# A change to a kernel

A Trainium2 kernel in raw Bass. Each change is traced through the code before it is run; then its result is given, and at the end why.

## The inputs

From the reference program:

~~~python
kernel_name = 'mk_conv_preact_d4_conv_nchw64_2818c5'
~~~

The reference program's inputs, by name, type and shape:

~~~text
x: float32 [8, 64, 96, 96]
L0_conv_W_qkv: float32 [384, 64]
L0_conv_W_out: float32 [64, 128]
L0_conv_b_out: float32 [64]
L0_conv_gamma: float32 [64]
L0_conv_beta: float32 [64]
L1_conv_W_off: float32 [128, 64, 3, 3]
L1_conv_W_conv: float32 [64, 64, 3, 3]
L1_conv_b_conv: float32 [64]
L2_conv_weight: float32 [64, 64, 3, 3]
L2_conv_bias: float32 [64]
L3_conv_weight: float32 [64, 64, 3, 3]
L3_conv_bias: float32 [64]
L3_conv_cm_weight: float32 [27, 72, 3, 3]
L3_conv_cm_bias: float32 [27]
~~~

## The kernel

This version passes the check below. Parts that the changes do not touch are left out, as marked.

~~~python
from contextlib import ExitStack
import concourse.bass as bass
from concourse import mybir
ALU = mybir.AluOpType
ACT = mybir.ActivationFunctionType
AX = mybir.AxisListType
F32 = mybir.dt.float32
I32 = mybir.dt.int32
C = 64
HW = 96
TOK = HW * HW
PAD1 = HW + 2
PAD2 = HW + 4
CHUNK = 1024
NCHUNK = TOK // CHUNK
TILES = TOK // 128
ROWS = 4
RT = HW // ROWS
PAIRS = RT // 2
RN = ROWS * HW
KK = 9
R = 2
DROWS = 8
DN = DROWS * HW
STEP_W = HW + 2 * R - 1
GROUPS = TILES // 2
STEPS = 4
GN = 256
NG = 4
# ... lines 30 to 36 left out
PIECES = PAD2 * PAD2 // CUT
LAST_GROUPS = 4
PART_TILES = (0, 6, 18, 36, 54, 72)
PARTS = len(PART_TILES) - 1
# ... lines 41 to 55 stand in the diff
SUM_PLACES = ((0,), (), (), (1,), (), (), (2,), (), (3,), (), (), ())
COSINE_PLACES = ((), (0,), (), (), (1,), (), (), (2,), (), (3,), (), ())
OFFSET_PLACES = {True: (((0, 0), (0, 1)), ((0, 2),), ((0, 3),), ((1, 0),), ((1, 1),), ((1, 2),), ((1, 3),),
# ... lines 59 to 69 left out
FAR_BITS = 1
assert R == 2
class Chain:
    def __init__(self, engine, sem):
        self.engine, self.sem, self.count, self.before = engine, sem, 0, None
    def after(self):
        if self.before is not None:
            self.engine.wait_ge(*self.before)
            self.before = None
        return self.engine
    def own(self, instruction):
        instruction.then_inc(self.sem, 1)
        self.count += 1
        self.before = (self.sem, self.count)
        return self.before
    def named(self, instruction, sem, value):
        instruction.then_inc(sem, 1)
        self.before = (sem, value)
        return self.before
    def at(self, earlier):
        self.engine.wait_ge(*earlier)
        return self.engine
    def restart(self):
        if self.before is not None:
            self.after()
            self.engine.sem_inc(self.sem, 1)
            self.count += 1
        if self.count:
            self.engine.sem_clear(self.sem)
        self.count = 0
def build(nc, x, Wqkv, Wout, b_out, gamma, beta, Woff, Wconv, b_conv, W2, b2, W3, b3, Wcm, bcm, out):
# ... lines 101 to 104 left out
    with ExitStack() as ctx:
        def sb(name, shape, dt=F32):
            return ctx.enter_context(nc.sbuf_tensor(name, shape, dt))
        def dram(name, shape):
            return nc.dram_tensor(name, shape, F32, kind="Internal").ap()
        def sem(name):
# ... lines 111 to 120 left out
        R1 = sb("region1", [128, PAD2 * PAD2])
        R2 = sb("region2", [128, PAD1 * PAD1])
        T = sb("work", [128, 12 * DN + (DROWS + 2 * R) * STEP_W])
        ident = sb("ident", [128, 128])
# ... lines 125 to 136 left out
        wcm = sb("wcm", [128, KK, 64])
        wcs = sb("wcs", [128, 3, 64])
# ... lines 139 to 149 stand in the diff
        m_bd = sb("m_bd", [128, 2, 128])
        t1_sb = sb("t1_sb", [128, 2, C])
# ... lines 152 to 154 left out
        zero = sb("zero", [128, 2 * C])
        taps = sb("taps", [128, 2 * R + 3])
# ... lines 157 to 160 left out
        W = sb("weighted_corners", [128, 4, KK * C])
        VT = sb("sampled_by_channel", [128, 2, 5, GN])
        res = sb("res", [128, GN])
        ob = sb("ob", [128, GN])
        V = W[:, 0:2]
        ps = ctx.enter_context(nc.psum_tensor("ps", [128, 8, 512], F32))
        gathered = [sem(f"gathered{i}") for i in range(NG)]
        setup_dma, setup_pool, setup_v, setup_pe, setup_s = map(sem, (
            "setup_dma", "setup_pool", "setup_v", "setup_pe", "setup_s"))
        dve_own, act_own = sem("dve_own"), sem("act_own")
        setup_stored = sem("setup_stored")
        x_loaded = [sem(f"x_loaded{i}") for i in range(3)]
        gn_in, gn_avg, gn_var, gn_sd, gn_ready = map(sem, ("gn_in", "gn_avg", "gn_var", "gn_sd", "gn_ready"))
        staged, k_mm, k_sub, k_exp, k_norm, q_mm, q_max, q_exp, q_tr, q_cp = map(sem, (
            "staged", "k_mm", "k_sub", "k_exp", "k_norm", "q_mm", "q_max", "q_exp", "q_tr", "q_cp"))
# ... lines 176 to 184 stand in the diff
        n_copied, n_squared, n_tr, tab_cp, borders, cst_zeroed = map(sem, (
            "n_copied", "n_squared", "n_tr", "tab_cp", "borders", "cst_zeroed"))
        dots_loaded, norm_floor, norm_root, cos_made, cos_stored = map(sem, (
            "dots_loaded", "norm_floor", "norm_root", "cos_made", "cos_stored"))
        tab_put = (sem("tab_put0"), sem("tab_put1"))
        cos_put = (sem("cos_put0"), sem("cos_put1"))
        prods, cos_mm, cos_cp = map(sem, ("prods", "cos_mm", "cos_cp"))
        cs_loaded = (sem("cs_loaded0"), sem("cs_loaded1"))
        om_mm, om_cp, om_tr, om_tcp = map(sem, ("om_mm", "om_cp", "om_tr", "om_tcp"))
        meta_made, meta_put = map(sem, ("meta_made", "meta_put"))
        meta_loaded = (sem("meta_loaded0"), sem("meta_loaded1"))
        gather_may_start = sem("gather_may_start")
        weighted, transposed, vt_copied, proj_done, group_added, res_loaded, out_stored = map(sem, (
            "weighted", "transposed", "vt_copied", "proj_done", "group_added", "res_loaded", "out_stored"))
        x_flat1, x_flat2 = R1[:, 0:TOK], R2[:, 0:TOK]
        pad2_1 = R1[:, :].rearrange("p (h w) -> p h w", w=PAD2)
        pad1_2 = R2[:, :].rearrange("p (h w) -> p h w", w=PAD1)
        xs = T[:, 0:CHUNK]
        ek = T[:, CHUNK:3 * CHUNK]
# ... lines 204 to 215 stand in the diff
        cst = [T[:, cst_0 + i * cst_n:cst_0 + (i + 1) * cst_n].rearrange("p (h w) -> p h w", w=PAD2) for i in range(2)]
        omt = [T[:, cst_0 + 2 * cst_n + i * RN:cst_0 + 2 * cst_n + (i + 1) * RN] for i in range(2)]
        sums = T[0:96, 0:PAD1 * HW].rearrange("p (h w) -> p h w", w=HW)
        nst = [T[:, i * RN:(i + 1) * RN] for i in range(2)]
# ... lines 220 to 230 left out
        def rows(v):
            return v.rearrange("p (h w) -> p h w", w=HW)
        def setup():
# ... lines 234 to 276 left out
            with nc.Block(no_gpsimd_drain=True) as block:
                @block.sync
                def _(sp):
                    for dst, src in loads:
                        sp.dma_start(dst, src).then_inc(setup_dma, 16)
                @block.gpsimd
                def _(pool):
                    chain = Chain(pool, setup_pool)
                    def band(m, size, value, width=128):
                        chain.own(chain.after().memset(m, value))
                        v = m.rearrange("p (g d) -> p g d", d=size)
                        chain.own(chain.after().affine_select(out=v, in_=v, pattern=[[-size, width // size], [0, size]],
                                                              compare_op=ALU.is_ge, fill=0.0, base=0, channel_multiplier=1))
                        chain.own(chain.after().affine_select(out=v, in_=v, pattern=[[size, width // size], [0, size]],
                                                              compare_op=ALU.is_ge, fill=0.0, base=size - 1, channel_multiplier=-1))
                    band(ident[:, :], 1, 1.0)
# ... lines 293 to 300 stand in the diff
                                                 allow_small_or_imprecise_dtypes=True))
                    chain.own(chain.after().iota(kyk.rearrange("p (a b) -> p a b", a=3), pattern=[[1, 3], [0, 3]], base=-1,
# ... lines 303 to 309 stand in the diff
                        steps.append((s_offt[:, k].rearrange("p i c -> p (i c)"), 128, [
                            (woff[64 * i:64 * i + 64, :, k, 64 * i:64 * i + 64], (64 * i, 64 * i + 64, 2)) for i in range(2)]))
# ... lines 312 to 404 left out
                def _(pe):
                    pe.wait_ge(setup_pool, POOL_OPS)
                    pe.wait_ge(setup_v, 2)
                    for q, (src, cols, copies) in enumerate(steps):
# ... lines 409 to 413 left out
                        pe.matmul(ps[0:m, q % 8, 0:cols], src, ident[0:cols, 0:cols], start=True, stop=True).then_inc(setup_pe, 1)
                    pe.wait_ge(setup_v, 2 + (len(steps) + 1) // 2)
                    pe.wait_ge(setup_s, len(steps) // 2)
                    for i in range(2):
                        mm = pe.matmul(ps[0:96, 0, 64 * i:64 * i + 64], w2rep[:, i].rearrange("p r m -> p (r m)"), ident[0:C, 0:C],
                                       start=True, stop=True)
                    mm.then_inc(setup_pe, 1)
            with nc.Block(no_gpsimd_drain=True) as block:
                @block.sync
                def _(sp):
                    sp.sem_clear(range(setup_dma.num, dve_own.num + 1))
            return stores
        def cosine_weights():
            pieces = []
            for dx in range(3):
                for i in range(2):
                    for dy in range(3):
                        pieces.append((wcs[dx * 8 + i * 4:dx * 8 + i * 4 + 4, dy, 27 * i:27 * i + 27],
                                       Wcm[:, C + 4:C + 8, dy, dx].rearrange("o c -> c o")))
                        for k in range(4):
                            r = 24 + k * 6 + dx * 2 + i
                            pieces.append((wcs[r:r + 1, dy, 27 * i:27 * i + 27],
                                           Wcm[:, C + 3 - k:C + 4 - k, dy, dx].rearrange("o c -> c o")))
# ... lines 437 to 448 stand in the diff
                x1p = x1_dram[bass.ds(p * 128, 128), :]
                x3p = x3_dram[bass.ds(p * 128, 128), :]
                metap = meta_dram[bass.ds(p * 128, 128), :]
# ... lines 452 to 461 left out
            def _(sp):
                def load_meta(g, slot):
                    sp.dma_start(metas[:, slot, :], meta_before[:, bass.ds((g + OWN_GROUPS) * META, META)]).then_inc(meta_loaded[slot], 16)
# ... lines 465 to 473 left out
                def store_out(g):
                    _, out_of, w = group_words(g)
                    sp.wait_ge(group_added, g + 2)
                    sp.dma_start(out_of[:, w], ob[:, :]).then_inc(out_stored, 16)
# ... lines 478 to 628 left out
            def _(v):
# ... lines 630 to 710 left out
                def steps_of(g, slot, steps, sum_on_pe=True, first=False):
                    if sample or (isinstance(g, int) and g >= OWN):
                        for s in steps:
                            weigh(g, slot, s, sum_on_pe)
                            if s == 1 and not first:
                                finish(g - 1)
# ... lines 717 to 804 left out
                steps_of(G_NORM, G_NORM % 2, (2, 3))
                v.wait_ge(x1_stored, 16)
                zero_border(pad1_2, 1, PAD1)
# ... lines 808 to 890 stand in the diff
                for j in range(4):
                    for e in range(3):
# ... lines 893 to 895 left out
                        for i in range(2):
                            im = slice(64 * i, 64 * i + 64)
                            for h in range(2):
                                of = slice(64 * h, 64 * h + 64)
                                t = 2 * q + (h + i) % 2
                                xt = R1[im, t * RN:(t + 1) * RN]
                                ins = ch.after().scalar_tensor_tensor(out=xt, in0=ps[of, 2 * (q % 2) + i, 0:RN], scalar=c_conv[im], in1=xt,
# ... lines 903 to 1016 left out
            def _(act):
# ... lines 1018 to 1032 left out
                def steps_of(g, steps):
                    if sample or (isinstance(g, int) and g >= OWN):
                        for s in steps:
                            if s is not None:
                                turned(g, s)
# ... lines 1038 to 1048 left out
                with act.Fori(0, NCHUNK) as c:
# ... lines 1050 to 1055 left out
                    for i in range(2):
                        act.wait_ge(q_max, c * 2 + (i + 1))
                        nc.scalar.activation(half(eq, i), bank2(i), ACT.Exp, bias=nmq[:, i:i + 1],
                                             accum_out=sumq[:, i:i + 1]).then_inc(q_exp, 1)
                    steps_of(c, (1,))
                    for i in range(2):
                        act.wait_ge(q_tr, c * 2 + (i + 1))
                        nc.scalar.copy(half(eqT, i), bank2(i)).then_inc(q_cp, 1)
                    steps_of(c, (2,))
                    act.wait_ge(y_mm, c + 1)
                    nc.scalar.activation(R1[:, bass.ds(c * CHUNK, CHUNK)], bank2(1), ACT.Identity, bias=c_out).then_inc(y_cp, 1)
# ... lines 1067 to 1069 left out
                for c in range(NCHUNK):
                    w = slice(c * CHUNK, c * CHUNK + CHUNK)
                    affine(R1[:, w], R1[:, w]).then_inc(y_scaled, 1)
                steps_of(G_NORM, (0,))
                act.wait_ge(x1_ready, NCHUNK)
                act.dma_start(x1p, x_flat2).then_inc(x1_stored, 16)
# ... lines 1076 to 1136 stand in the diff
                with act.Fori(0, 4) as j:
                    steps_of(j + G_CONV[0], range(STEPS))
                root(3)
                act.wait_ge(gn_ready, 4)
                normalize_upper(pad1_2[:, 1:1 + HW, 1:1 + HW], rows(x_flat1), xn2_ready)
                with act.Fori(0, 2) as j:
                    for e in range(12):
                        t = j * 12 + e
                        act.wait_ge(c2_sum, t + 1)
                        for r in range(3):
                            p6 = slice(32 * r, 32 * r + 6)
                            ins = nc.scalar.copy(sums[p6, bass.ds(t * ROWS + r, ROWS), :], rows(ps[p6, e % 4, 0:RN]))
                        ins.then_inc(c2_copied, 1)
# ... lines 1150 to 1193 left out
                def biased(q, e):
                    act.wait_ge(om_mm, q + 3)
                    act.wait_ge(om_tr, q + 1)
                    nc.scalar.activation(omt[e], ps[:, e, 0:RN], ACT.Identity, bias=bcm_sb[:, :]).then_inc(om_cp, 1)
                def kept(q, e):
# ... lines 1199 to 1204 left out
                    nc.scalar.copy(omT[:, bass.ds(q * 6, 6), :].rearrange("p (h a) j -> p h a j", h=2), turned_om[:, :, :, 0:54]).then_inc(om_tcp, 1)
# ... lines 1206 to 1220 left out
                offset_steps(PAIRS)
            @block.tensor
# ... lines 1223 to 1230 stand in the diff
                def group_mean(q, matrix):
                    pe.wait_ge(gn_in, q + 1)
                    pe.matmul(ps[:, 0, 0:2], matrix, st2[:, :], start=True, stop=True).then_inc(gn_avg, 1)
                def project(i):
                    for k in range(5):
                        mm = pe.matmul(ps[64 * i:64 * i + 64, 7, 0:GN], w3[:, k, :], VT[:, i, k, :], start=k == 0, stop=k == 4,
                                       tile_position=(0, 64 * i))
                    mm.then_inc(proj_done, 1)
                def turn(g, s, sum_on_pe):
                    pe.wait_ge(weighted, g * STEPS + (s + 1 + CREDIT))
                    pe.wait_ge(vt_copied, g * STEPS + (s + 1))
                    for m in range(5):
                        out_m = ps[:, 5, 128 * m:128 * m + 128] if m < 4 else ps[0:64, 6, 0:128]
                        if sum_on_pe:
                            for q in range(4):
                                mm = pe.matmul(out_m, W[:, q, 128 * m:min(128 * m + 128, KK * C)], ident[:, :],
                                               start=q == 0, stop=q == 3, is_transpose=True)
                        else:
                            mm = pe.transpose(out_m, V[:, s % 2, 128 * m:min(128 * m + 128, KK * C)], ident[:, :])
                    mm.then_inc(transposed, 1)
                    if s == STEPS - 1:
                        pe.wait_ge(group_added, g + 1)
# ... lines 1253 to 1255 left out
                def steps_of(g, steps, sum_on_pe=True):
                    if sample or (isinstance(g, int) and g >= OWN):
                        for s in steps:
                            if s is not None:
                                turn(g, s, sum_on_pe)
# ... lines 1261 to 1265 left out
                with pe.Fori(0, NCHUNK) as c:
# ... lines 1267 to 1287 left out
                    for i in range(2):
                        pe.wait_ge(q_cp, c * 2 + (i + 1))
                        pe.wait_ge(k_norm, c * 2 + (i + 1))
                        for t in range(8):
                            q = slice(128 * (8 * i + t), 128 * (8 * i + t) + 128)
                            mm = pe.matmul(ps[:, 0, 128 * i:128 * i + 128], eqT[:, q], ek[:, q], start=t == 0, stop=t == 7)
                        mm.then_inc(m_mm, 1)
                    steps_of(c, (2,))
                    pe.wait_ge(m_cp, c * 2 + 2)
                    for i in range(2):
                        mm = pe.matmul(ps[:, 0, 256 + 64 * i:320 + 64 * i], m_bd[:, i, :], wout[:, :], start=True, stop=True)
                    mm.then_inc(t1_mm, 1)
                    pe.wait_ge(t1_cp, c + 1)
                    for i in range(2):
                        mm = pe.matmul(ps[64 * i:64 * i + 64, 0, 384:448], wv[:, :], t1_sb[:, i, :], start=True, stop=True,
                                       tile_position=(0, 64 * i))
                    mm.then_inc(at_mm, 1)
                    pe.wait_ge(at_cp, c + 1)
                    for h in range(2):
                        mm = pe.matmul(ps[:, 2 + h, :], at_bd[:, :], xs[:, 512 * h:512 * h + 512], start=True, stop=True)
                    mm.then_inc(y_mm, 1)
# ... lines 1309 to 1313 left out
                def offset_bank(e, j, b):
                    out_rows = ps[:, b, 0:RN].rearrange("p (h w) -> p h w", w=HW)
                    for n, k in enumerate((4, 0, 1, 2, 3, 5, 6, 7, 8)):
                        dy, dx = k // 3 - 1, k % 3 - 1
                        top = 1 if dy < 0 and isinstance(j, int) and j == 0 and b == 0 else 0
                        bottom = ROWS - 1 if dy > 0 and isinstance(j, int) and j == 5 and b == 3 else ROWS
# ... lines 1320 to 1337 stand in the diff
                for e in range(2):
                    with pe.Fori(0, 4) as j:
# ... lines 1340 to 1342 left out
                pe.wait_ge(deformed, 13)
                pe.wait_ge(borders, 1)
                def conv_quadrants(q):
                    b = 2 * (q % 2)
                    pe.wait_ge(conv_added, q + 1)
                    for k in range(KK):
                        for i in range(2):
                            im = slice(64 * i, 64 * i + 64)
                            for h in range(2):
                                to = slice(64 * h, 64 * h + 64)
                                rhs = conv_rhs(pad1_2, 1, (2 * q + (h + i) % 2) * ROWS, k // 3 - 1, k % 3 - 1)
                                mm = pe.matmul(ps[to, b + i, 0:RN], wconv[im, k, :], rhs[im],
                                               start=k == 0, stop=k == KK - 1, tile_position=(64 * i, 64 * h))
                    mm.then_inc(conv_mm, 1)
# ... lines 1357 to 1436 left out
        def stage(p, prepare, sample, ahead=False):
# ... lines 1438 to 1475 left out
~~~

## The check

Each version is built for the chip and then run in the instruction-level simulator with its race detector on. The run must end, and the outputs must be finite and agree with the reference within bounds. A version can fail by a data race, a semaphore race, a deadlock, NaN or inf, wrong values, a read of memory that it has not written, or a refusal by the build. The simulator fills memory that was never written with NaN and refuses most reads of bytes that still belong to an earlier tile.

## Change 1, to the kernel above

~~~diff
--- before.py
+++ after.py
@@ -41,15 +41,14 @@
 CREDIT = 8
 EPS = 1e-5
 G_NORM = NCHUNK
-G_TAPS = (G_NORM + 1, G_NORM + 1 + 6)
-G_CONV = (G_TAPS[1] + 6, G_TAPS[1] + 10)
+G_TAPS = G_NORM + 1
+DTILES = 12
+G_CONV = (G_TAPS + DTILES, G_TAPS + DTILES + 4)
 G_COSINES = G_CONV[1] + 4
 G_OFFSETS = G_COSINES + 2
 assert G_OFFSETS + LAST_GROUPS == GROUPS
 OWN_GROUPS = 2
 OWN = GROUPS - OWN_GROUPS
-PLACES = {0: ((), (), (), (), (), ()),
-          1: (((0, 0),), (), ((0, 1),), ((0, 2),), ((0, 3),), ())}
 NORM_PLACES = {1: (0,), 7: (1,)}
 PART_ORDER = (2, 1, 3, 0)
 CONV_PLACES = ((0,), (1, 2), (3,))
@@ -139,11 +138,12 @@
         w3 = sb("w3", [128, 5, C])
         chan = sb("chan", [128, 6])
         bcm_sb = sb("bcm_sb", [128, 1])
-        neg_y = sb("neg_y", [128, HW])
         srcpos = sb("srcpos", [128, HW])
-        by = sb("by", [128, TILES, KK])
-        bx = sb("bx", [128, TILES, KK])
+        by = sb("by", [128, TILES, KK], mybir.dt.bfloat16)
+        bx = sb("bx", [128, TILES, KK], mybir.dt.bfloat16)
+        sides = sb("sides", [128, 2, RN])
         small = sb("small", [128, 64])
+        excess = sb("excess", [128, 2])
         bst = sb("bst", [128, RT, 6])
         st2 = sb("st2", [128, 2])
         at_bd = sb("at_bd", [128, 128])
@@ -176,9 +176,12 @@
         m_mm, m_cp, t1_mm, t1_cp, at_mm, at_cp, y_mm, y_cp = map(sem, (
             "m_mm", "m_cp", "t1_mm", "t1_cp", "at_mm", "at_cp", "y_mm", "y_cp"))
         y_scaled, x1_ready, x1_stored, xn1_ready = map(sem, ("y_scaled", "x1_ready", "x1_stored", "xn1_ready"))
-        off_mm, off_read, parts_x, hats_y, hat_used, max_tr, deformed = map(sem, (
-            "off_mm", "off_read", "parts_x", "hats_y", "hat_used", "max_tr", "deformed"))
-        steps_made, chosen_free, defaults, defaults_seen = map(sem, ("steps_made", "chosen_free", "defaults", "defaults_seen"))
+        off_mm, off_read, max_tr, deformed, steps_made = map(sem, ("off_mm", "off_read", "max_tr", "deformed", "steps_made"))
+        side_x, side_y, parts_x, parts_y = map(sem, ("side_x", "side_y", "parts_x", "parts_y"))
+        far_default, near_default, rows_default, defaults_seen, rows_seen = map(sem, (
+            "far_default", "near_default", "rows_default", "defaults_seen", "rows_seen"))
+        side_x_used, side_y_used, parts_used, far_free, near_free, rows_free = map(sem, (
+            "side_x_used", "side_y_used", "parts_used", "far_free", "near_free", "rows_free"))
         x1_back, conv_mm, conv_added = map(sem, ("x1_back", "conv_mm", "conv_added"))
         xn2_ready, c2_sum, c2_copied, c2_mm, c2_added = map(sem, ("xn2_ready", "c2_sum", "c2_copied", "c2_mm", "c2_added"))
         x3_stored, xn3_ready = sem("x3_stored"), sem("xn3_ready")
@@ -204,12 +207,14 @@
         eq = T[:, 3 * CHUNK:5 * CHUNK]
         eqT = T[:, 5 * CHUNK:7 * CHUNK]
         u_, v_ = T[:, 0:DN], T[:, DN:2 * DN]
-        cx = T[:, 2 * DN:6 * DN].rearrange("p (b n) -> p b n", b=4)
-        near_w, far_w, right_side = (T[:, q * DN:(q + 1) * DN] for q in range(2, 5))
-        hy = T[:, 6 * DN:8 * DN].rearrange("p (b n) -> p b n", b=2)
-        inner, prod, prod2, prod3 = (T[:, q * DN:(q + 1) * DN] for q in range(8, 12))
-        near_steps = [T[:, q * DN:(q + 1) * DN] for q in (8, 9)]
-        far_steps = [T[:, q * DN:(q + 1) * DN] for q in (10, 11)]
+        near_5, far_5 = (T[:, (4 + 5 * q) * RN:(9 + 5 * q) * RN].rearrange("p (a n) -> p a n", a=5) for q in range(2))
+        both_5 = T[:, 4 * RN:14 * RN].rearrange("p (q a n) -> p q a n", q=2, a=5)
+        rows_3 = T[:, 14 * RN:17 * RN].rearrange("p (a n) -> p a n", a=3)
+        weights_y = T[:, 17 * RN:20 * RN].rearrange("p (a n) -> p a n", a=3)
+        far_w, near_w = T[:, 20 * RN:21 * RN], T[:, 21 * RN:22 * RN]
+        rows_other = T[:, 22 * RN:24 * RN].rearrange("p (a n) -> p a n", a=2)
+        far_scratch = [T[:, 22 * RN + 256 * q:22 * RN + 256 * q + 2 * HW] for q in range(3)]
+        right_side, lower_side = sides[:, 0], sides[:, 1]
         steps_x = T[:, 12 * DN:].rearrange("p (h w) -> p h w", w=STEP_W)
         omT = T[:, 0:TILES * 54].rearrange("p (t j) -> p t j", j=54)
         cst_n, cst_0 = (2 * ROWS + 2) * PAD2, TILES * 54
@@ -293,8 +298,6 @@
                     band(pair_avg[:, :], 2, 0.5)
                     band(oct_avg[:, :], 8, 0.125)
                     band(head_mask[:, :], 32, 1.0)
-                    chain.own(chain.after().iota(neg_y[:, :], pattern=[[-1, HW]], base=0, channel_multiplier=0,
-                                                 allow_small_or_imprecise_dtypes=True))
                     chain.own(chain.after().iota(srcpos[:, :], pattern=[[1, HW]], base=0, channel_multiplier=0,
                                                  allow_small_or_imprecise_dtypes=True))
                     chain.own(chain.after().iota(ty, pattern=[[128, TILES]], base=0, channel_multiplier=1,
@@ -303,7 +306,7 @@
                                                  channel_multiplier=0, allow_small_or_imprecise_dtypes=True))
                     chain.own(chain.after().iota(kxk.rearrange("p (a b) -> p a b", a=3), pattern=[[0, 3], [1, 3]], base=-1,
                                                  channel_multiplier=0, allow_small_or_imprecise_dtypes=True))
-                POOL_OPS = 4 * 3 + 5
+                POOL_OPS = 4 * 3 + 4
                 def transposes():
                     steps = []
                     for k in range(KK):
@@ -437,12 +440,11 @@
             return pieces
         def program(block, p, prepare, sample, ahead):
             before = p - 1
-            tiles_groups = (1, 1) if sample else (0, 0)
             scale, shift = small[:, 0:1], small[:, 1:2]
             gm = small[:, 2:4]
             var, sd = small[:, 4:5], small[:, 5:6]
             mv, tmp1 = small[:, 6:8], small[:, 8:9]
-            mx, mxrow = small[:, 9:10], small[0:1, 10:11]
+            mxrow = small[0:1, 10:11]
             c_out, c_gamma, c_beta, c_conv, c_b2, c_b3 = (chan[:, j:j + 1] for j in range(6))
             if prepare:
                 x_of = lambda pair: xin[bass.ds(pair * 128, 128), :]
@@ -808,83 +810,110 @@
                 ch.after()
                 v.nop().then_inc(borders, 1)
                 ch.restart()
-                nx_b = neg_y[:, :].unsqueeze(1).to_broadcast([128, DROWS, HW])
-                for e in range(2):
-                    with v.Fori(0, 6) as j:
-                        t = j + 6 * e
-                        y0 = j * DROWS + 48 * e
-                        def place(at):
-                            if at == 2:
-                                v.wait_ge(max_tr, t + 1)
-                                ch.own(ch.after().tensor_reduce(mxrow, ps[0:1, 7, GN:GN + 128], AX.X, ALU.max))
-                            for gi, s in PLACES[tiles_groups[e]][at]:
-                                steps_of(j + G_TAPS[e], (j + G_TAPS[e]) % 2, (s,))
-                        ny_b = neg_y[:, bass.ds(y0, DROWS)].unsqueeze(2).to_broadcast([128, DROWS, HW])
-                        u3, v3 = rows(u_), rows(v_)
-                        around = pad2_1[:, bass.ds(y0, DROWS + 2 * R), :]
-                        ch.named(ch.after().tensor_tensor(steps_x, around[:, :, 1:], around[:, :, :PAD2 - 1], ALU.subtract), steps_made, t + 1)
-                        place(0)
-                        dst = pad1_2[:, bass.ds(y0 + 1, DROWS), 1:1 + HW]
-                        def row_weight(ia, earlier):
-                            v.wait_ge(hats_y, t * 5 + (ia + 1))
-                            to = dst if ia == 0 else rows(near_steps[ia % 2])
-                            return ch.named(ch.at(earlier).tensor_tensor(to, rows(hy[:, ia % 2]), rows(near_steps[ia % 2]), ALU.mult),
-                                            hat_used, t * 5 + (ia + 1 + 2))
-                        def accumulate(ia, earlier):
-                            ch.named(ch.at(earlier).tensor_tensor(dst, dst, rows(near_steps[ia % 2]), ALU.add), chosen_free, t * 4 + (ia + 1))
-                        ch.after()
-                        whole = weighted_row = None
-                        for ia in range(2 * R + 1):
-                            n, f = near_steps[ia % 2], far_steps[ia % 2]
-                            straight = pad2_1[:, bass.ds(y0 + ia, DROWS), R:R + HW]
-                            v.wait_ge(defaults, t * 5 + (ia + 1))
-                            v.nop().then_inc(defaults_seen, 1)
-                            f_chosen = ch.own(v.copy_predicated(rows(f), rows(right_side).bitcast(I32), steps_x[:, ia:ia + DROWS, R + 1:R + 1 + HW]))
-                            n_chosen = ch.own(v.copy_predicated(rows(n), rows(right_side).bitcast(I32), steps_x[:, ia:ia + DROWS, R:R + HW]))
-                            if ia > 0:
-                                weighted_row = row_weight(ia - 1, ch.before if sample else whole)
-                            if ia == 0:
-                                v.wait_ge(parts_x, t + 1)
-                            f_part = ch.own(ch.at(ch.before if sample else f_chosen).tensor_tensor(f, far_w, f, ALU.mult))
-                            if ia > 1:
-                                accumulate(ia - 1, ch.before if sample else weighted_row)
-                            n_part = ch.own(ch.at(ch.before if sample else n_chosen).tensor_tensor(n, near_w, n, ALU.mult))
-                            f_whole = ch.own(ch.at(ch.before if sample else f_part).tensor_tensor(rows(f), rows(f), straight, ALU.add))
-                            whole = ch.own(ch.at(f_whole).tensor_tensor(n, n, f, ALU.add))
-                            place(ia + 1)
-                        weighted_row = row_weight(2 * R, whole)
-                        accumulate(2 * R, weighted_row)
-                        ch.after()
-                        v.sem_inc(dve_own, 1)
-                        largest = v.value_load(mxrow.bitcast(I32))
-                        with v.If(largest >= FAR_BITS):
-                            v.sem_clear(dve_own)
-                            cc = Chain(v, dve_own)
-                            cc.own(cc.after().tensor_tensor(u3, u3, ny_b, ALU.subtract))
-                            cc.own(cc.after().tensor_tensor(v3, v3, nx_b, ALU.subtract))
-                            cc.own(cc.after().tensor_scalar(T[:, 0:2 * DN], T[:, 0:2 * DN], 0.0, float(HW - 1), ALU.max, ALU.min))
-                            cc.own(cc.after().tensor_copy(dst, zero[:, 0:1].unsqueeze(2).to_broadcast([128, DROWS, HW])))
+                def steps_of_rows(t):
+                    around = pad2_1[:, bass.ds(t * DROWS, DROWS + 2 * R), :]
+                    ch.named(ch.after().tensor_tensor(steps_x, around[:, :, 1:], around[:, :, :PAD2 - 1], ALU.subtract), steps_made, t + 1)
+                def from_steps(h, dx):
+                    of = steps_x[:, h * ROWS:h * ROWS + ROWS, dx:dx + HW]
+                    part, row, col = (list(d) for d in of.ap)
+                    return bass.AP(of.tensor, of.offset, [part, [row[0], 2 * R + 1], row, col])
+                def sample_beside(t, s):
+                    steps_of(t + G_TAPS, (t + G_TAPS) % 2 if isinstance(t, int) else slot_beside, (s,))
+                def half_tile(t, h, following):
+                    q = t * 2 + (h + 1)
+                    y0 = t * DROWS + h * ROWS
+                    rows5 = lambda a: a.rearrange("p a (h w) -> p a h w", w=HW)
+                    right = rows(right_side).unsqueeze(1).to_broadcast([128, 2 * R + 1, ROWS, HW])
+                    for a, dx, ready, used in ((far_5, R + 1, far_default, None), (near_5, R, near_default, side_x_used)):
+                        v.wait_ge(ready, q)
+                        if used is None:
+                            v.wait_ge(side_x, q)
+                            ch.after()
+                        v.nop().then_inc(defaults_seen, 1)
+                        ins = ch.after().copy_predicated(rows5(a), right.bitcast(I32), from_steps(h, dx))
+                        if used is None:
+                            ch.own(ins)
+                        else:
+                            ch.named(ins, used, q + 1)
+                    v.wait_ge(side_y, q)
+                    ch.after()
+                    v.nop().then_inc(defaults_seen, 1)
+                    lower = lower_side.bitcast(I32)
+                    ch.own(ch.after().copy_predicated(both_5[:, :, 0:2, :], lower.unsqueeze(1).unsqueeze(1).to_broadcast([128, 2, 2, RN]),
+                                                      both_5[:, :, 4:2:-1, :]))
+                    v.wait_ge(rows_default, q)
+                    v.nop().then_inc(defaults_seen, 1)
+                    ch.named(ch.after().copy_predicated(rows_3[:, 0:2], lower.unsqueeze(1).to_broadcast([128, 2, RN]), rows_other), side_y_used, q + 1)
+                    if h == 1 and following:
+                        steps_of_rows(t + 1)
+                    sample_beside(t, 2 * h)
+                    v.wait_ge(parts_x, q)
+                    three = lambda a: a.unsqueeze(1).to_broadcast([128, R + 1, RN])
+                    f, n = far_5[:, 0:R + 1], near_5[:, 0:R + 1]
+                    ch.own(ch.after().tensor_tensor(f, f, three(far_w), ALU.mult))
+                    ch.named(ch.after().tensor_tensor(n, n, three(near_w), ALU.mult), parts_used, q + 1)
+                    ch.own(ch.after().tensor_tensor(f, f, rows_3, ALU.add))
+                    ch.named(ch.after().tensor_tensor(n, n, f, ALU.add), far_free, q + 1)
+                    v.wait_ge(parts_y, q)
+                    ch.named(ch.after().tensor_tensor(rows_3, n, weights_y, ALU.mult), near_free, q + 1)
+                    if h == 1:
+                        v.wait_ge(max_tr, t + 1)
+                        ch.own(ch.after().tensor_reduce(mxrow, ps[0:1, 7, GN:GN + 128], AX.X, ALU.max))
+                    ch.own(ch.after().tensor_tensor(rows_3[:, 0], rows_3[:, 0], rows_3[:, 1], ALU.add))
+                    ch.named(ch.after().tensor_tensor(pad1_2[:, bass.ds(y0 + 1, ROWS), 1:1 + HW], rows(rows_3[:, 0]), rows(rows_3[:, 2]), ALU.add),
+                             rows_free, q + 1)
+                    if h == 0:
+                        sample_beside(t, 1)
+                def far_rows(cc, t, part):
+                    few = lambda a: a.rearrange("p (h w) -> p h w", w=HW)
+                    uv = slice(2 * HW * part, 2 * HW * part + 2 * HW)
+                    u3, v3 = few(u_[:, uv]), few(v_[:, uv])
+                    hr, hs, tmp = (few(a) for a in far_scratch)
+                    y0 = t * DROWS + 2 * part
+                    dst = pad1_2[:, bass.ds(y0 + 1, 2), 1:1 + HW]
+                    cc.own(cc.after().tensor_tensor(u3, u3, srcpos[:, bass.ds(y0, 2)].unsqueeze(2).to_broadcast([128, 2, HW]), ALU.add))
+                    cc.own(cc.after().tensor_tensor(v3, v3, srcpos[:, :].unsqueeze(1).to_broadcast([128, 2, HW]), ALU.add))
+                    for a in (u3, v3):
+                        cc.own(cc.after().tensor_scalar(a, a, 0.0, float(HW - 1), ALU.max, ALU.min))
+                    cc.own(cc.after().tensor_copy(dst, zero[:, 0:1].unsqueeze(2).to_broadcast([128, 2, HW])))
+                    cc.restart()
+                    with v.Fori(0, HW) as r:
+                        cc.own(cc.after().tensor_scalar(hr, u3, srcpos[:, bass.ds(r, 1)], None, ALU.subtract))
+                        cc.own(cc.after().scalar_tensor_tensor(out=hr, in0=hr, scalar=-1.0, in1=hr, op0=ALU.mult, op1=ALU.max))
+                        cc.own(cc.after().tensor_scalar(hr, hr, -1.0, 1.0, ALU.mult, ALU.add))
+                        cc.own(cc.after().tensor_scalar(hr, hr, 0.0, None, ALU.max))
+                        cc.restart()
+                        with v.Fori(0, HW) as s:
+                            cc.own(cc.after().tensor_scalar(hs, v3, srcpos[:, bass.ds(s, 1)], None, ALU.subtract))
+                            cc.own(cc.after().scalar_tensor_tensor(out=hs, in0=hs, scalar=-1.0, in1=hs, op0=ALU.mult, op1=ALU.max))
+                            cc.own(cc.after().tensor_scalar(hs, hs, -1.0, 1.0, ALU.mult, ALU.add))
+                            cc.own(cc.after().scalar_tensor_tensor(out=hs, in0=hs, scalar=0.0, in1=hr, op0=ALU.max, op1=ALU.mult))
+                            cc.own(cc.after().tensor_scalar(tmp, hs, R1[:, bass.ds((r + 2) * PAD2 + s + 2, 1)], None, ALU.mult))
+                            cc.own(cc.after().tensor_tensor(dst, dst, tmp, ALU.add))
                             cc.restart()
-                            hr, hs = rows(inner), rows(prod)
-                            tmp = rows(T[:, 2 * DN:3 * DN])
-                            with v.Fori(0, HW) as r:
-                                cc.own(cc.after().tensor_scalar(hr, u3, srcpos[:, bass.ds(r, 1)], None, ALU.subtract))
-                                cc.own(cc.after().scalar_tensor_tensor(out=hr, in0=hr, scalar=-1.0, in1=hr, op0=ALU.mult, op1=ALU.max))
-                                cc.own(cc.after().tensor_scalar(hr, hr, -1.0, 1.0, ALU.mult, ALU.add))
-                                cc.own(cc.after().tensor_scalar(hr, hr, 0.0, None, ALU.max))
-                                cc.restart()
-                                with v.Fori(0, HW) as s:
-                                    cc.own(cc.after().tensor_scalar(hs, v3, srcpos[:, bass.ds(s, 1)], None, ALU.subtract))
-                                    cc.own(cc.after().scalar_tensor_tensor(out=hs, in0=hs, scalar=-1.0, in1=hs, op0=ALU.mult, op1=ALU.max))
-                                    cc.own(cc.after().tensor_scalar(hs, hs, -1.0, 1.0, ALU.mult, ALU.add))
-                                    cc.own(cc.after().scalar_tensor_tensor(out=hs, in0=hs, scalar=0.0, in1=hr, op0=ALU.max, op1=ALU.mult))
-                                    cc.own(cc.after().tensor_scalar(tmp, hs, R1[:, bass.ds((r + 2) * PAD2 + s + 2, 1)], None, ALU.mult))
-                                    cc.own(cc.after().tensor_tensor(dst, dst, tmp, ALU.add))
-                                    cc.restart()
-                        v.nop().then_inc(deformed, 1)
-                        ch.before = None
+                def deform_tile(t, following):
+                    for h in range(2):
+                        half_tile(t, h, following)
+                    ch.after()
+                    v.sem_inc(dve_own, 1)
+                    largest = v.value_load(mxrow.bitcast(I32))
+                    with v.If(largest >= FAR_BITS):
                         v.sem_clear(dve_own)
-                        ch.count = 0
+                        cc = Chain(v, dve_own)
+                        for part in range(DROWS // 2):
+                            far_rows(cc, t, part)
+                    v.nop().then_inc(deformed, 1)
+                    ch.before = None
+                    v.sem_clear(dve_own)
+                    ch.count = 0
+                    sample_beside(t, 3)
+                    ch.restart()
+                steps_of_rows(0)
+                ch.restart()
+                with v.Fori(0, DTILES - 1) as t:
+                    slot_beside = (t + G_TAPS) % 2
+                    deform_tile(t, True)
+                deform_tile(DTILES - 1, False)
                 ch.own(v.memset(sums[:, :, :], 0.0))
                 ch.restart()
                 v.wait_ge(x1_back, 16)
@@ -1076,61 +1105,64 @@
                 root(2)
                 act.wait_ge(gn_ready, 3)
                 normalize_upper(pad2_1[:, 2:2 + HW, 2:2 + HW], rows(x_flat2), xn1_ready)
-                steps_of(G_NORM, (1, 2, 3))
-                for e in range(2):
-                    with act.Fori(0, 6) as j:
-                        t = j + 6 * e
-                        def place(at):
-                            for gi, s in PLACES[tiles_groups[e]][at]:
-                                steps_of(j + G_TAPS[e], (s,))
-                        off = ps[:, 0:4, 0:RN]
+                steps_of(G_NORM, (1, 2))
+                with act.Fori(0, DTILES) as t:
+                    for h in range(2):
+                        q = t * 2 + (h + 1)
+                        off = ps[:, 2 * h:2 * h + 2, 0:RN]
                         off_d = off.rearrange("p b (n d) -> p b n d", d=2)
-                        four = lambda a: a.rearrange("p (b n) -> p b n", b=4)
-                        act.wait_ge(off_mm, t + 1)
+                        off_v, off_u = off_d[:, :, :, 1], off_d[:, :, :, 0]
+                        two = lambda a: a.rearrange("p (b n) -> p b n", b=2)
+                        one, minus_one = taps[:, 2 * R + 1:2 * R + 2], taps[:, R + 1:R + 2]
+                        act.wait_ge(off_mm, q)
+                        act.wait_ge(side_x_used, q)
+                        ch.own((ch.after(), nc.scalar.activation(two(right_side), off_v, ACT.Relu))[1])
+                        ch.named((ch.after(), nc.scalar.activation(right_side, right_side, ACT.Abs))[1], side_x, q)
+                        act.wait_ge(side_y_used, q)
+                        ch.own((ch.after(), nc.scalar.activation(two(lower_side), off_u, ACT.Relu))[1])
+                        ch.named((ch.after(), nc.scalar.activation(lower_side, lower_side, ACT.Abs))[1], side_y, q)
+                        act.wait_ge(parts_used, q)
+                        ch.own((ch.after(), nc.scalar.activation(two(near_w), off_v, ACT.Abs))[1])
+                        ch.own((ch.after(), nc.scalar.activation(far_w, near_w, ACT.Relu, bias=minus_one))[1])
+                        ch.own(nc.scalar.activation(near_w, near_w, ACT.Relu, bias=one, scale=-1.0))
+                        ch.named((ch.after(), nc.scalar.activation(near_w, near_w, ACT.Identity, bias=one, scale=-1.0))[1], parts_x, q)
+                        def default_steps(to, dx, ready):
+                            of = steps_x[:, h * ROWS:h * ROWS + ROWS, dx:dx + HW]
+                            part, row, col = (list(d) for d in of.ap)
+                            nc.scalar.mul(to.rearrange("p a (h w) -> p a h w", w=HW),
+                                          bass.AP(of.tensor, of.offset, [part, [row[0], 2 * R + 1], row, col]), -1.0).then_inc(ready, 1)
+                        if h == 0:
+                            act.wait_ge(steps_made, t + 1)
+                        act.wait_ge(far_free, q)
+                        default_steps(far_5, R - 2, far_default)
+                        act.wait_ge(near_free, q)
+                        default_steps(near_5, R - 1, near_default)
+                        far_y, near_y, here_y = (weights_y[:, a] for a in range(3))
+                        ch.own((ch.after(), nc.scalar.activation(two(here_y), off_u, ACT.Abs))[1])
+                        ch.own((ch.after(), nc.scalar.activation(far_y, here_y, ACT.Relu, bias=minus_one))[1])
+                        ch.own(nc.scalar.activation(near_y, here_y, ACT.Abs, bias=minus_one))
+                        ch.own((ch.after(), nc.scalar.activation(near_y, near_y, ACT.Relu, bias=one, scale=-1.0))[1])
+                        ch.named(nc.scalar.activation(here_y, here_y, ACT.Relu, bias=one, scale=-1.0), parts_y, q)
+                        act.wait_ge(rows_free, q)
                         act.wait_ge(deformed, t + 1)
-                        ch.own((ch.after(), nc.scalar.copy(four(v_), off_d[:, :, :, 1]))[1])
-                        ch.own(nc.scalar.copy(four(u_), off_d[:, :, :, 0]))
-                        def look_for_far():
-                            ch.after()
-                            ch.own(nc.scalar.activation(off, off, ACT.Abs))
-                            ch.after()
-                            ch.named(nc.scalar.activation(off, off, ACT.Relu, bias=taps[:, 2 * R + 2:2 * R + 3], accum_out=mx), off_read, t + 2)
-                        def default_neighbours(ia):
-                            if ia == 0:
-                                act.wait_ge(steps_made, t + 1)
-                                act.wait_ge(chosen_free, t * 4 + 1)
-                            elif ia == 2:
-                                act.wait_ge(hat_used, t * 5 + 3)
-                            elif ia > 2:
-                                act.wait_ge(chosen_free, t * 4 + (ia - 1))
-                            nc.scalar.mul(rows(near_steps[ia % 2]), steps_x[:, ia:ia + DROWS, R - 1:R - 1 + HW], -1.0)
-                            nc.scalar.mul(rows(far_steps[ia % 2]), steps_x[:, ia:ia + DROWS, R - 2:R - 2 + HW], -1.0).then_inc(defaults, 1)
-                        ch.after()
-                        ch.own(nc.scalar.activation(right_side, v_, ACT.Relu))
-                        ch.after()
-                        ch.own(nc.scalar.activation(right_side, right_side, ACT.Abs))
-                        default_neighbours(0)
-                        ch.own(nc.scalar.activation(near_w, v_, ACT.Abs))
-                        ch.after()
-                        ch.own(nc.scalar.activation(far_w, near_w, ACT.Relu, bias=taps[:, 3:4]))
-                        ch.own(nc.scalar.activation(near_w, near_w, ACT.Relu, bias=taps[:, 5:6], scale=-1.0))
-                        ch.after()
-                        ch.named(nc.scalar.activation(near_w, near_w, ACT.Identity, bias=taps[:, 5:6], scale=-1.0), parts_x, t + 1)
-                        default_neighbours(1)
-                        for ia in range(2 * R + 1):
-                            if ia >= 2:
-                                place(ia - 2)
-                                default_neighbours(ia)
-                            act.wait_ge(hat_used, t * 5 + (ia + 1))
-                            ch.after()
-                            ch.own(nc.scalar.activation(hy[:, ia % 2], u_, ACT.Abs, bias=taps[:, ia:ia + 1]))
-                            ch.after()
-                            ch.named(nc.scalar.activation(hy[:, ia % 2], hy[:, ia % 2], ACT.Relu, bias=taps[:, 5:6], scale=-1.0), hats_y, t * 5 + (ia + 1))
-                            if ia == 0:
-                                look_for_far()
-                        for at in (3, 4, 5):
-                            place(at)
-                        ch.restart()
+                        for a in range(2 * R + 1):
+                            if a == 0:
+                                act.nop().then_inc(rows_seen, 1)
+                            to = rows_3[:, a] if a <= R else rows_other[:, 2 * R - a]
+                            ins = nc.scalar.copy(rows(to), pad2_1[:, bass.ds(t * DROWS + (h * ROWS + a), ROWS), R:R + HW])
+                        ins.then_inc(rows_default, 1)
+                        for to, of in ((v_, off_v), (u_, off_u)):
+                            ch.own((ch.after(), nc.scalar.copy(two(to[:, h * RN:h * RN + RN]), of))[1])
+                        ch.own((ch.after(), nc.scalar.activation(off, off, ACT.Abs))[1])
+                        ch.named((ch.after(), nc.scalar.activation(off, off, ACT.Relu, bias=taps[:, 2 * R + 2:2 * R + 3],
+                                                                   accum_out=excess[:, h:h + 1]))[1], off_read, q)
+                        if h == 0:
+                            steps_of(t + (G_TAPS - 1), (3,))
+                        else:
+                            steps_of(t + G_TAPS, (1,))
+                        steps_of(t + G_TAPS, (2 * h,))
+                    ch.restart()
+                steps_of(G_TAPS + DTILES - 1, (3,))
                 act.wait_ge(x1_stored, 16)
                 act.wait_ge(deformed, 13)
                 act.dma_start(x_flat1, x1p).then_inc(x1_back, 16)
@@ -1223,8 +1255,8 @@
             def _(pe):
                 own = 0 if sample else OWN
                 for s_, count in ((transposed, 2 + own * STEPS), (vt_copied, 1 + own * STEPS), (proj_done, 2 + 2 * own),
-                                  (group_added, 1 + own), (out_stored, 16 * (1 + own)), (off_read, 1), (deformed, 1),
-                                  (hat_used, 2), (chosen_free, 1), (conv_added, 2)):
+                                  (group_added, 1 + own), (out_stored, 16 * (1 + own)), (deformed, 1), (side_x_used, 1), (side_y_used, 1),
+                                  (parts_used, 1), (far_free, 1), (near_free, 1), (rows_free, 1), (conv_added, 2)):
                     pe.sem_inc(s_, count)
                 if not sample:
                     pe.sem_inc(res_loaded, 16 * OWN)
@@ -1320,18 +1352,20 @@
                         left, right = max(0, -dx), HW - max(0, dx)
                         rhs = pad2_1[:, bass.ds(j * 16 + 4 * b + (2 + dy + top), bottom - top), 2 + dx + left:2 + dx + right]
                         mm = pe.matmul(out_rows[:, top:bottom, left:right], woff[:, e, k, :], rhs, start=n == 0, stop=n == KK - 1)
-                    if b == 3:
+                    if b % 2 == 1:
                         mm.then_inc(off_mm, 1)
                 def offset_tile(e, j, following):
                     t = j + 6 * e
-                    for at in range(6):
-                        for gi, s in PLACES[tiles_groups[e]][at]:
-                            steps_of(j + G_TAPS[e], (s,))
-                        if at == 0:
-                            pe.wait_ge(off_read, t + 2)
-                            pe.matmul(ps[0:1, 7, GN:GN + 128], mx, ident[:, :], start=True, stop=True).then_inc(max_tr, 1)
-                        if at < 4 and following is not None:
-                            offset_bank(*following, at)
+                    for h in range(2):
+                        pe.wait_ge(off_read, t * 2 + (h + 1))
+                        if h == 1:
+                            for i in range(2):
+                                mm = pe.matmul(ps[0:1, 7, GN:GN + 128], excess[:, i:i + 1], ident[:, :], start=i == 0, stop=i == 1)
+                            mm.then_inc(max_tr, 1)
+                        for i in range(2):
+                            if following is not None:
+                                offset_bank(*following, 2 * h + i)
+                            steps_of(t + G_TAPS, (2 * h + i,))
                 for b in range(4):
                     offset_bank(0, 0, b)
                     steps_of(G_NORM, ((), (2,), (3,), ())[b])
~~~

### Trace

1. The diff in order.
- Constants: `G_TAPS` becomes 10, `DTILES = 12`, `G_CONV` = (22, 26), `PLACES` goes.
- SBUF: `neg_y` goes, `by`/`bx` become bf16, `sides` and `excess` arrive.
- Semaphores: about nine more, with new names.
- `T` views: `near_5`, `far_5`, `rows_3`, `weights_y`, `far_w`, `near_w`, `rows_other`, `far_scratch`.
- Setup: one iota less, `POOL_OPS` 4*3+4.
- Vector: the deform loop becomes `half_tile` twice per tile.
- Scalar: the loop follows in halves, banks 2h and 2h+1.
- Tensor: new credits, `off_mm` per two banks, `max_tr` as two accumulating matmuls in bank 7.

2. Constants and space. The old `G_CONV[0]` was 10+6+6 = 22, and 10+12 = 22. Space changes by -384 (neg_y) - 2592 (half of by and bx) + 3072 (sides) + 8 = +104 bytes, which is small. The bf16 grids probably hold integer positions near 0..96, exact in bf16; their filling lines are left out. One iota is removed and `POOL_OPS` falls by one, so `setup_pool` agrees.

3. `T` layout in RN = 384 units: u/v 0–4, near_5 4–9, far_5 9–14, rows_3 14–17, weights_y 17–20, far_w 20–21, near_w 21–22, rows_other 22–24. 24*RN = 12*DN, where `steps_x` starts. `far_scratch` ends at 22*RN+512+192 = +704, inside 768. `from_steps` reads rows up to 4+4+3 = 11 of 12 and columns up to 3+96 = 99 = `STEP_W`. No access leaves its view.

4. Are the credits right? First half, q = 1: Scalar waits for `side_x_used`, `side_y_used`, `parts_used`, `far_free`, `near_free`, `rows_free` >= 1, each seeded with 1 by Tensor; Vector raises each to q+1 = 2. For t=5, h=1, q=12: Scalar waits for 12, produced by half q=11. The last is q=24, met by half 23. `off_read` loses its seed, and Tensor now waits for t*2+h+1, i.e. 1, 2, ..., 24, matching one increment per half. `deformed` is seeded 1; tile t waits for t+1; 13 stands at the end.

5. Which reads guard each buffer? `right_side` is last read by the near `copy_predicated`, which raises `side_x_used`. `lower_side` is last read by the rows copy, raising `side_y_used`. far_w and near_w are last read at the two multiplies; the second raises `parts_used`. far_5 is last read by the add into n (`far_free`). near_5 and weights_y are last read by the multiply that raises `near_free`, and Scalar waits for `near_free` before it writes weights_y. rows_3 ends with `rows_free`. All Scalar writes sit behind the matching wait.

6. `steps_x`: Vector overwrites it for t+1 in h=1 after both predicated copies, whose waits `far_default` and `near_default` >= 2t+2 cover Scalar's reads. Scalar for tile t+1 waits for `steps_made` t+2, the value `steps_of_rows(t + 1)` reaches. For the last tile `following` is False, so nothing extra is written.

7. Could `rows_other` collide with `far_scratch`? The far branch runs before `deformed` rises, and Scalar's copies for the next tile follow `act.wait_ge(deformed, t + 1)`. u_ and v_ are also written after it. For tile t Vector reads them only after `max_tr`, which follows `off_read` 2t+2. That suspicion closes.

8. Is the arithmetic the same? near_w becomes 1 - relu(1-|v|) = min(|v|,1), far_w relu(|v|-1). Right steps are steps[2] and steps[3]; left ones are the negated steps[1] and steps[0]. These telescope from the centre correctly. Vertically, weights are relu(|u|-1), relu(1-||u|-1|), relu(1-|u|) for rows 0, 1, 2; for u>0 rows 4 and 3 replace 0 and 1 (`both_5[:, :, 4:2:-1, :]`, and `rows_other[:, 2R - a]` puts a=4 at 0 and a=3 at 1). `excess` sums nonnegative halves, so zero still means no far offset. In the far branch u + srcpos equals the old u - neg_y.

9. `excess` reuse: Scalar's h=0 of t+1 rewrites column 0. It first waits for `off_mm` 2t+3, raised by bank 1 of the following tile, which Tensor issues in h=0, before the max matmul of tile t in h=1. So `off_mm` 2t+3 does not order it. Does another wait?

10. Scalar in t+1 also waits for `deformed` t+2 ahead of its u/v copies and `excess` write. Vector raises that after `v.wait_ge(max_tr, t + 1)`, which the second max matmul increments. The write is ordered after the read, so step 9 closes there.

11. Deadlock. In tile t Scalar copies groups in the order (t-1,3), (t,0), (t,1), (t,2). Tensor turns 0,1,2,3; Vector weighs 0 and 1 in h=0, 2 in h=1, 3 after `deformed`. `off_read` of each half precedes Scalar's copies in that half, so Tensor's next banks start. Tile 0: banks 0 and 1 raise `off_mm` to 1 before G_NORM's step 2, so Scalar can finish h=0 and then copy (9,3). `max_tr` needs `off_read` 2t+2, whose waits all come from half 2t+1 or earlier, or from Scalar's copies of steps 3 and 0, already weighed. For the last tile `steps_of(G_TAPS + DTILES - 1, (3,))` supplies the missing copy. No cycle appears.

12. Bank 7. `project` writes columns 0:256; the max matmul writes 256:384 on partition 0. Does `finish(g - 1)` overlap it? Formerly Vector waited for `max_tr` before step 1 and `finish`. Now Vector calls `finish` after weighing step 1 at the end of h=0, and the max matmul follows turn 1 plus `off_read` 2t+2. Those need step 1's `weighted` and earlier `rows_free`, not `finish`. If `finish` reads bank 7, no printed semaphore orders the two. Its lines are left out. Bytes are disjoint, and Scalar's whole h=1 sequence plus turn 1 lies between, so actual overlap is unlikely. The Trainium skill's PSUM page treats same-bank, same-quadrant access at once as a collision, so this stays a possible fault.

13. The project side: step 3's project waits for `group_added`, and step 3 is weighed after the max reduce, so bank 7's reduce is ordered before project. PSUM banks 0–3 are rewritten only after `off_read` of their own half.

14. Same-engine reads: Scalar reads `pad2_1` it normalized itself, behind `steps_made`, which Vector produced by reading the same tensor. `x1_back` overwrites R1 after `deformed` 13, which follows every `rows_default`.

15. Forecast: credits, guards, arithmetic and order hold. The riskiest new access is the bank 7 max matmul beside `finish`; byte disjointness and the long Scalar work behind `off_read` 2t+2 keep them apart, though no printed semaphore does. A pass is likelier than a reported bank conflict.

Verdict before the run: it passes the check (chance of passing: 66 in 100).

### Result

The version failed with a data race.

~~~text
PsumBankConflict: PSUM bank conflict (core 0): PE WRITE(ps) and the earlier DVE READ(ps) both use PSUM bank 7, partitions 0-31, and nothing orders them: the earlier instruction is DVE instruction #1454 and engine PE is only synchronized with DVE instructions through #1453.
Prior Instruction I-9432 : DVE TensorScalarPtr wait:S[weighted]>=R[DVE_tmp_9429] out=[dt.float32@ob_set:[[256, 128], [1, 256]]] in=[dt.float32@ps_set+3584:[[4096, 128], [1, 256]], dt.float32@chan_set+5:[[6, 128], [1, 1]], dt.float32@res_set:[[256, 128], [1, 256]]] op0=AluOpType.add reverse0=False op1=AluOpType.add reverse1=False apply_transpose=False is_tensor_scalar_addr=False is_scalar_tensor_tensor=True is_tensor_tensor_scan=False negate_second_output=False  update:S[group_added]++1
Current Instruction I-14162 :  PE Matmult wait:S[off_read]>=R[PE_tmp_14159] out=[dt.float32@ps_set+3840:[[4096, 1], [1, 128]]] in=[dt.float32@ident_set:[[128, 128], [1, 128]], dt.float32@excess_set:[[2, 128], [1, 1]]] start_tensor_calc=True stop_tensor_calc=False tile_size=(128, 32) tile_position=(0, 0) 
~~~

## Trying a fix

Step 12 found it: I-14162 is the bank 7 max matmul, I-9432 the read in `finish(g - 1)`, DVE #1454, one past the #1453 that PE knows. A repair needs PE to wait for that read's `group_added`, t + G_TAPS + 1, before the matmul; the write stays put.

~~~diff
--- before.py
+++ after.py
@@ -1360,4 +1360,5 @@
                         pe.wait_ge(off_read, t * 2 + (h + 1))
                         if h == 1:
+                            pe.wait_ge(group_added, t + (G_TAPS + 1))
                             for i in range(2):
                                 mm = pe.matmul(ps[0:1, 7, GN:GN + 128], excess[:, i:i + 1], ident[:, :], start=i == 0, stop=i == 1)
~~~

The seed 1 plus groups 0 to t+9 gives t+11, so the wait covers exactly the conflicting read. Vector reaches it in h=0 without needing `max_tr` t+1, so no cycle is expected; the projection it needs was likely issued in the previous tile. Without sampling, the seed 35 exceeds the largest count, 22. The remaining risk is a later fault that the first stopped from showing. Chance of passing: 80 in 100.

The patched version passed the check.

The run confirms the cure: the matmul now waits for the exact count that the read raises, in every tile, and nothing else in the change moves. It gives up the overlap of `finish` with that matmul and with the Tensor work queued directly behind it. The try's "needs" is too strong: `finish` moved behind Vector's `max_tr` wait would also order the pair, though that was not run. Without sampling the wait is already met by the seed. That the projection was issued a tile earlier rests on left-out lines, as its "likely" says. The patched version was not run on a chip.

## Why change 1 failed

Rule, from the Trainium skill's PSUM page: two engines' accesses to one bank and quadrant need an ordering, even at disjoint columns. Before the change, `place(2)` put `v.wait_ge(max_tr, t + 1)` ahead of step 1 and its `finish`, and step 3's `pe.wait_ge(group_added, g + 1)` kept the next tile's matmul behind that read.

On a chip the hazard is real: the page reports wrong data and `PSUM_COLLISION` when such accesses overlap. Whether the timing overlaps was not run.

The trace in hindsight. Step 12 reached the right pair and the missing order and kept it as a possible fault, but played it down: "Scalar's whole h=1 sequence plus turn 1 lies between, so actual overlap is unlikely". Likelihood orders nothing, and the work does not lie between. What Scalar's second half needs from Vector goes up to `rows_free`, raised before `sample_beside(t, 1)`, so it can run beside the weighing and `finish`. Turn 1 waits for `weighted` and `vt_copied`, not for `group_added`.

The body of `finish` is left out, but printed lines pointed to its read: `project` fills bank 7, and `store_out` waits for `group_added` before `ob` leaves. Step 15 is false where it says that "order" holds and that disjoint bytes and the Scalar work "keep them apart"; it weighed the open conflict as a pass. Steps 4 and 11, on credits and deadlock, hold; the patched version adds one wait to them and closes no cycle.

To carry over. When a reordering moves a PSUM access to the other side of another engine's access to the same bank and quadrant, find the semaphore that now orders the two; disjoint columns and long work in between do not count.
